# A change to a kernel

A Trainium2 kernel in Tile for eight cores. Each change is traced through the code before it is run; then its result is given, and at the end why.

## The inputs

From the reference program:

~~~python
kernel_name = 'mk_flamingo_gated_d1_seqx_r4_aeed24'
~~~

The reference program's inputs, by name, type and shape, before any split over the cores:

~~~text
x: bfloat16 [16, 256, 256]
ctx_1024: bfloat16 [16, 256, 256]
g_xattn: bfloat16 [1]
g_ffn: bfloat16 [1]
L0_xattn_w_q: bfloat16 [256, 256]
L0_xattn_b_q: bfloat16 [256]
L0_xattn_w_k: bfloat16 [256, 256]
L0_xattn_b_k: bfloat16 [256]
L0_xattn_w_v: bfloat16 [256, 256]
L0_xattn_b_v: bfloat16 [256]
L0_xattn_w_o: bfloat16 [256, 256]
L0_xattn_b_o: bfloat16 [256]
L0_ffn_conf_w: bfloat16 [8, 256]
L0_ffn_conf_b: bfloat16 [8]
L0_ffn_gate_w: bfloat16 [8, 1024, 256]
L0_ffn_up_w: bfloat16 [8, 1024, 256]
L0_ffn_down_w: bfloat16 [8, 256, 1024]
L0_ffn_wealth: bfloat16 [8]
~~~

## The kernel

This version passes the check below.

~~~python
import concourse.bass as bass
import concourse.tile as tile
from concourse import dve_ops, mybir
from concourse.libnrt import PhysicalAddress
from concourse.replica_groups import get_dma_mask_from_physical, logical_to_physical_core_id
BF = mybir.dt.bfloat16
F16 = mybir.dt.float16
F32 = mybir.dt.float32
I32 = mybir.dt.int32
U32 = mybir.dt.uint32
ALU = mybir.AluOpType
ACTF = mybir.ActivationFunctionType
AX = mybir.AxisListType
PSUM = bass.MemoryType.PSUM
ENGS = [mybir.EngineType.PE, mybir.EngineType.Activation, mybir.EngineType.DVE]
GROUPS = [list(range(8))]
ALL8 = ("core_a", "core_b", "hbm")
def input_shard_spec():
    return {
        "x": (ALL8, None, None),
        "ctx_1024": (ALL8, None, None),
        "L0_ffn_gate_w": (None, ALL8, None),
        "L0_ffn_up_w": (None, ALL8, None),
        "L0_ffn_down_w": (None, None, ALL8),
    }
def kernel(tc, ins, outs):
    nc = tc.nc
    from contextlib import ExitStack
    with ExitStack() as es:
        sb = es.enter_context(tc.tile_pool(name="sb", bufs=1))
        es.enter_context(tc.manual_schedule(engines=set(ENGS) | {mybir.EngineType.Pool}))
        yes = [sb.tile([128, 2, 512], BF, name=f"ye{i}") for i in range(3)]
        identf = sb.tile([128, 128], F32, name="identf")
        ident = sb.tile([128, 128], BF, name="ident")
        nc.gpsimd.memset(identf[:], 0.0)
        nc.gpsimd.affine_select(out=identf[:], in_=identf[:], compare_op=ALU.not_equal, fill=1.0, base=0, pattern=[[-1, 128]], channel_multiplier=1)
        nc.gpsimd.tensor_copy(out=ident[:], in_=identf[:])
        es1 = es.enter_context(ExitStack())
        p1 = es1.enter_context(tc.tile_pool(name="p1", bufs=1))
        wk = es1.enter_context(tc.tile_pool(name="wk", bufs=2))
        def row(ap):
            return ap.rearrange("(o n) -> o n", o=1)
        x_sb = sb.tile([128, 4, 256], BF, name="x_sb")
        ctx_sb = p1.tile([128, 4, 256], BF, name="ctx_sb")
        wnat = {n: p1.tile([128, 2, 256], BF, name=f"wnat_{n}") for n in "qkvo"}
        gate_sb = p1.tile([128, 8, 256], BF, name="gate_sb")
        up_sb = p1.tile([128, 8, 256], BF, name="up_sb")
        down_sb = p1.tile([128, 8, 2, 128], BF, name="down_sb")
        def load_w(eng, n):
            eng.dma_start(out=wnat[n][:], in_=ins[f"L0_xattn_w_{n}"][:].rearrange("(o p) d -> p o d", p=128))
        nc.sync.dma_start(out=x_sb[:], in_=ins["x"][:].rearrange("b (t p) d -> p (b t) d", p=128))
        nc.scalar.dma_start(out=ctx_sb[:], in_=ins["ctx_1024"][:].rearrange("b (t p) d -> p (b t) d", p=128))
        load_w(nc.sync, "q")
        load_w(nc.scalar, "k")
        misc = sb.tile([1, 32], BF, name="misc")
        nc.vector.memset(misc[:], 0.0)
        conf_sb = sb.tile([8, 256], BF, name="conf_sb")
        brow = {}
        for n in ("q", "k"):
            brow[n] = sb.tile([1, 16, 32], BF, name=f"brow_{n}")
            nc.vector.memset(brow[n][:], 0.0)
            if n == "k":
                nc.vector.memset(brow[n][:, :, 16:17], 1.0)
            nc.sync.dma_start(out=brow[n][:, :, 0:16], in_=row(ins[f"L0_xattn_b_{n}"][:]).rearrange("o (h d) -> o h d", d=16))
        table = sb.tile([1, 2], F32, name="table")
        nc.vector.memset(table[:], 0.0)
        nc.scalar.activation(out=table[:, 1:2], in_=table[:, 0:1], func=ACTF.Exp)
        load_w(nc.scalar, "v")
        nc.sync.dma_start(out=conf_sb[:], in_=ins["L0_ffn_conf_w"][:])
        nc.sync.dma_start(out=misc[:, 0:1], in_=row(ins["g_xattn"][:]))
        nc.sync.dma_start(out=misc[:, 1:2], in_=row(ins["g_ffn"][:]))
        nc.sync.dma_start(out=misc[:, 8:16], in_=row(ins["L0_ffn_conf_b"][:]))
        nc.sync.dma_start(out=misc[:, 16:24], in_=row(ins["L0_ffn_wealth"][:]))
        bocol = sb.tile([128, 2], BF, name="bocol")
        nc.sync.dma_start(out=bocol[:], in_=ins["L0_xattn_b_o"][:].rearrange("(c p) -> p c", p=128))
        brow["o"] = sb.tile([1, 1, 256], BF, name="brow_o")
        nc.sync.dma_start(out=brow["o"][:, 0, :], in_=row(ins["L0_xattn_b_o"][:]))
        ball = p1.tile([128, 1, 256], BF, name="ball")
        nc.sync.dma_start(out=ball[:, 0, :], in_=row(ins["L0_xattn_b_v"][:]).to_broadcast([128, 256]))
        load_w(nc.sync, "o")
        nc.scalar.dma_start(out=gate_sb[:], in_=ins["L0_ffn_gate_w"][:].rearrange("e p d -> p e d"))
        nc.sync.dma_start(out=up_sb[:], in_=ins["L0_ffn_up_w"][:].rearrange("e p d -> p e d"))
        nc.sync.dma_start(out=down_sb[:], in_=ins["L0_ffn_down_w"][:].rearrange("e (o p) i -> p e o i", p=128))
        ones = sb.tile([1, 128], BF, name="ones")
        nc.vector.memset(ones[:], 1.0)
        onesf = sb.tile([1, 128], F32, name="onesf")
        nc.vector.memset(onesf[:], 1.0)
        mhalf = sb.tile([128, 2], F32, name="mhalf")
        nc.vector.memset(mhalf[:], -0.5)
        wT = {}
        for n in ("q", "k"):
            wT[n] = p1.tile([128, 2, 16, 32], BF, name=f"wT_{n}")
            nc.vector.memset(wT[n][:], 0.0)
        va, mpad = [], []
        for b in range(2):
            mpad.append(p1.tile([128, 2, 16, 32], BF, name=f"mpad{b}"))
            nc.gpsimd.memset(mpad[b][:], 0.0)
        iota8 = sb.tile([128, 2, 2, 8], F32, name="iota8")
        pre = sb.tile([128, 2, 3, 16], F32, name="pre")
        slots = sb.tile([128, 512], F16, name="slots")
        onesb = sb.tile([128, 128], BF, name="onesb")
        tri = sb.tile([128, 128], BF, name="tri")
        for b in range(2):
            va.append(p1.tile([128, 2, 16, 17], BF, name=f"va{b}"))
        def late_constants():
            for b in range(2):
                nc.gpsimd.memset(va[b][:, :, :, 16:17], 1.0)
            nc.gpsimd.iota(iota8[:], pattern=[[0, 2], [0, 2], [1, 8]], base=0, channel_multiplier=0, allow_small_or_imprecise_dtypes=True)
            nc.gpsimd.memset(pre[:], 0.0)
            nc.gpsimd.iota(slots[:], pattern=[[1, 512]], base=1, channel_multiplier=0, allow_small_or_imprecise_dtypes=True)
            nc.gpsimd.memset(onesb[:], 1.0)
            nc.gpsimd.affine_select(out=tri[:], in_=onesb[:], compare_op=ALU.is_gt, fill=0.0, base=0, pattern=[[1, 128]], channel_multiplier=-1)
            for t_ in yes:
                nc.gpsimd.memset(t_[:], 0.0)
        all_w = [sb.tile([128, 8, 768], BF, name=f"all_w{e}") for e in range(8)]
        with tc.tile_pool(name="ps1", bufs=1, space=PSUM) as ps:
            def pE(shape=(128, 512), dt=F32):
                return ps.tile(list(shape), dt, name="pE", tag="E", bufs=4)
            def pM():
                return ps.tile([128, 2, 256], F32, name="pM", tag="M", bufs=3)
            bank = ps.tile([128, 512], F32, name="bank", tag="P", bufs=1)
            def ln_stats(src):
                st = wk.tile([128, 2, 6], F32, name="ln_st", tag="ln_st")
                mv = wk.tile([128, 2, 2], F32, name="ln_mv", tag="ln_mv")
                rs = wk.tile([128, 2], F32, name="ln_rs", tag="ln_rs")
                for i in range(2):
                    nc.vector.bn_stats(out=st[:, i, :], in_=src[:, i, :])
                for i in range(2):
                    nc.vector.bn_aggr(out=mv[:, i, :], in_=st[:, i, :])
                nc.vector.tensor_scalar(rs[:], mv[:, :, 1], 1e-5, None, ALU.add)
                nc.gpsimd.tensor_tensor(out=rs[:], in0=rs[:], in1=mhalf[:], op=ALU.pow)
                return mv, rs
            def turn_tokens(dst, src, b):
                pt = pE((128, 2, 256), BF)
                for qt in range(2):
                    for ib in range(2):
                        nc.tensor.transpose(pt[:, ib, qt * 128:(qt + 1) * 128], src[:, 2 * b + qt, ib * 128:(ib + 1) * 128], ident[:])
                nc.scalar.copy(out=dst[:, :, b * 256:(b + 1) * 256], in_=pt[:])
            def turn_w(n, pt):
                for ib in range(2):
                    for ob in range(2):
                        nc.tensor.transpose(pt[:, ib, ob * 128:(ob + 1) * 128], wnat[n][:, ob, ib * 128:(ib + 1) * 128], ident[:])
                if n in ("q", "k"):
                    nc.vector.tensor_copy(out=wT[n][:, :, :, 0:16], in_=pt[:].rearrange("p i (h d) -> p i h d", d=16))
                else:
                    wT[n] = p1.tile([128, 2, 256], BF, name=f"wT_{n}")
                    nc.scalar.copy(out=wT[n][:], in_=pt[:])
            xn = p1.tile([128, 4, 256], BF, name="xn")
            xT = p1.tile([128, 2, 512], BF, name="xT")
            xnT = p1.tile([128, 2, 512], BF, name="xnT")
            ctxT = p1.tile([128, 2, 512], BF, name="ctxT")
            qp = p1.tile([128, 4, 512], BF, name="qp")
            kp = p1.tile([128, 4, 512], BF, name="kp")
            def heat(n, where=None):
                where = bank[:, 384:512] if where is None else where[:, 0, 0:128]
                for _ in range(n):
                    nc.tensor.matmul(where, lhsT=ident[:], rhs=ident[:], start=True, stop=True)
            stats = {0: ln_stats(x_sb[:, 0:2, :])}
            def norm(b, eng=nc.vector):
                mv, rs = stats[b]
                for i in range(2):
                    eng.tensor_scalar(xn[:, 2 * b + i, :], x_sb[:, 2 * b + i, :], mv[:, i, 0:1], rs[:, i:i + 1], ALU.subtract, ALU.mult)
            heat(24)
            turn_tokens(ctxT, ctx_sb, 0)
            norm(0)
            turn_w("q", pE((128, 2, 256), BF))
            turn_w("k", pE((128, 2, 256), BF))
            turn_tokens(ctxT, ctx_sb, 1)
            pcol = pE((128, 8))
            for i, n in enumerate(("q", "k")):
                for g in range(4):
                    nc.tensor.matmul(pcol[:, i * 4 + g:i * 4 + g + 1], lhsT=brow[n][:, g * 4:(g + 1) * 4, :].rearrange("p h d -> p (h d)"), rhs=ones[:, 0:1], start=True, stop=True)
            bcol = sb.tile([128, 8], F32, name="bcol")
            nc.vector.tensor_scalar(bcol[:, 0:4], pcol[:, 0:4], 0.25, None, ALU.mult)
            nc.vector.tensor_copy(out=bcol[:, 4:8], in_=pcol[:, 4:8])
            def proj(n, g, b):
                pe = pE((128, 256))
                bt = slice(b * 256, (b + 1) * 256)
                src, dst, i = (xnT, qp, g) if n == "q" else (ctxT, kp, 4 + g)
                for ib in range(2):
                    nc.tensor.matmul(pe[:], lhsT=wT[n][:, ib, g * 4:(g + 1) * 4, :].rearrange("p h d -> p (h d)"), rhs=src[:, ib, bt], start=(ib == 0), stop=(ib == 1))
                nc.scalar.activation(out=dst[:, g, bt], in_=pe[:], func=ACTF.Identity, bias=bcol[:, i:i + 1], scale=0.25 if n == "q" else 1.0)
            stats[1] = ln_stats(x_sb[:, 2:4, :])
            norm(1, nc.gpsimd)
            late_constants()
            turn_tokens(xnT, xn, 0)
            proj("k", 0, 0)
            heat(5)
            proj("q", 0, 0)
            turn_w("v", pE((128, 2, 256), BF))
            heat(5)
            def both(g, b):
                return lambda: (proj("k", g, b), proj("q", g, b))
            def proj_v(b):
                pv = pE((128, 2, 256))
                for kt in range(2):
                    for ib in range(2):
                        nc.tensor.matmul(pv[:, kt, :], lhsT=ctxT[:, ib, b * 256 + kt * 128:b * 256 + (kt + 1) * 128], rhs=wT["v"][:, ib, :], start=(ib == 0), stop=(ib == 1))
                return lambda: nc.vector.tensor_tensor(out=va[b][:, :, :, 0:16], in0=pv[:].rearrange("p t (h d) -> p t h d", d=16),
                                        in1=ball[:].to_broadcast([128, 2, 256]).rearrange("p t (h d) -> p t h d", d=16), op=ALU.add)
            my_w = [(p1 if e < 4 else sb).tile([128, 768], BF, name=f"my_w{e}") for e in range(8)]
            def turn_expert(e, copy, late=False):
                pt = pE((128, 768), BF)
                for ib in range(2):
                    nc.tensor.transpose(pt[:, ib * 128:(ib + 1) * 128], gate_sb[:, e, ib * 128:(ib + 1) * 128], ident[:])
                for ib in range(2):
                    nc.tensor.transpose(pt[:, 256 + ib * 128:256 + (ib + 1) * 128], up_sb[:, e, ib * 128:(ib + 1) * 128], ident[:])
                for ib in range(2):
                    nc.tensor.transpose(pt[:, 512 + ib * 128:512 + (ib + 1) * 128], down_sb[:, e, ib, :], ident[:])
                evac = lambda: copy(out=my_w[e][:], in_=pt[:])
                return evac if late else evac()
            early = {}
            mpads, pms, qas, pxs, pas, atts = {}, {}, {}, {}, {}, {}
            def at(i):
                return i // 4, i % 4, slice((i // 4) * 256, (i // 4 + 1) * 256)
            def scores(i, jp):
                b, g, bq = at(i)
                for j in (2 * jp, 2 * jp + 1):
                    if (i, j) not in pms:
                        pms[i, j] = pM()
                for qt in range(2):
                    for j in (2 * jp, 2 * jp + 1):
                        r = slice(32 * j, 32 * j + 32)
                        nc.tensor.matmul(pms[i, j][:, qt, :], lhsT=qp[r, g, b * 256 + qt * 128:b * 256 + (qt + 1) * 128], rhs=kp[r, g, bq], start=True, stop=True)
            def rowmax(i, j):
                b, g, bq = at(i)
                nc.vector.tensor_reduce(out=mpad[b][:, :, g * 4 + j, 16:17].rearrange("p t o -> p (t o)"), in_=pms.pop((i, j))[:], axis=AX.X, op=ALU.max, negate=True)
            def turn_max(i):
                b, g, bq = at(i)
                mt = bank[:, 272:400].bitcast(BF)
                for qt in range(2):
                    nc.tensor.transpose(mt[:, qt * 128:(qt + 1) * 128], mpad[b][:, qt, g * 4:(g + 1) * 4, :].rearrange("p h d -> p (h d)"), ident[:])
                qas[i] = mt
            def shift_q(i):
                b, g, bq = at(i)
                mt = qas[i]
                qas[i] = wk.tile([128, 256], BF, name="qa", tag="qa")
                nc.vector.tensor_tensor(out=qas[i][:], in0=mt, in1=qp[:, g, bq], op=ALU.add)
            def exps(i, jp):
                b, g, bq = at(i)
                pes = {j: early.pop((i, j), None) or pE((128, 2, 256)) for j in (2 * jp, 2 * jp + 1)}
                for kb in range(2):
                    for j in pes:
                        r = slice(32 * j, 32 * j + 32)
                        nc.tensor.matmul(pes[j][:, kb, :], lhsT=kp[r, g, b * 256 + kb * 128:b * 256 + (kb + 1) * 128], rhs=qas[i][r, :], start=True, stop=True)
                for j in pes:
                    pxs[i, j] = wk.tile([128, 2, 256], BF, name="pexp", tag="pexp", bufs=8)
                    nc.scalar.activation(out=pxs[i, j][:], in_=pes[j][:], func=ACTF.Exp)
            def weighted(i):
                b, g, bq = at(i)
                if g % 2 == 0:
                    pas[i // 2] = bank[:, 0:272].rearrange("p (q a h d) -> p q a h d", a=2, q=2, h=4)
                pa = pas[i // 2]
                for j in range(4):
                    px = pxs.pop((i, j))
                    for qt in range(2):
                        for kb in range(2):
                            nc.tensor.matmul(pa[:, qt, g % 2, j, :], lhsT=px[:, kb, qt * 128:(qt + 1) * 128], rhs=va[b][:, kb, g * 4 + j, :], start=(kb == 0), stop=(kb == 1))
            def normalise(i):
                b, g, bq = at(i)
                pa = pas[i // 2]
                if g == 1:
                    atts[b] = p1.tile([128, 2, 256], BF, name=f"att{b}")
                rc = wk.tile([128, 2, 8, 1], F32, name="rc", tag="rc")
                pa = pa.rearrange("p q a h d -> p q (a h) d")
                nc.vector.reciprocal(out=rc[:], in_=pa[:, :, :, 16:17])
                nc.vector.tensor_tensor(
                    out=atts[b][:, :, (g - 1) * 64:(g + 1) * 64].rearrange("p q (h d) -> p q h d", d=16),
                    in0=pa[:, :, :, 0:16], in1=rc[:].to_broadcast([128, 2, 8, 16]), op=ALU.mult)
            cst = {}
            def split3(src, n):
                parts = sb.tile([128, 3, 2, 8], BF, name=f"{n}_parts")
                rest = sb.tile([128, 2, 8], F32, name=f"{n}_rest")
                nc.gpsimd.tensor_copy(out=parts[:, 0], in_=src)
                nc.gpsimd.tensor_tensor(out=rest[:], in0=src, in1=parts[:, 0], op=ALU.subtract)
                nc.gpsimd.tensor_copy(out=parts[:, 1], in_=rest[:])
                nc.gpsimd.tensor_tensor(out=parts[:, 2], in0=rest[:], in1=parts[:, 1], op=ALU.subtract)
                return parts
            def prep0():
                miscf = sb.tile([1, 32], F32, name="miscf")
                nc.scalar.copy(out=miscf[:], in_=misc[:])
                conf_f = sb.tile([8, 256], F32, name="conf_f")
                nm = sb.tile([8, 1], F32, name="nm")
                nc.scalar.activation(out=conf_f[:], in_=conf_sb[:], func=ACTF.Copy, accum_out=nm[:])
                nc.gpsimd.tensor_scalar(nm[:], nm[:], 1.0 / 256.0, None, ALU.mult)
                nc.gpsimd.tensor_scalar(conf_f[:], conf_f[:], nm[:], None, ALU.subtract)
                cst.update(miscf=miscf, conf_f=conf_f)
            def prep12():
                both_p = pE((128, 48))
                nc.tensor.matmul(both_p[:, 0:32], lhsT=onesf[:], rhs=cst["miscf"][:], start=True, stop=True)
                for ib in range(2):
                    nc.tensor.transpose(both_p[:, 32 + ib * 8:40 + ib * 8], cst["conf_f"][:, ib * 128:(ib + 1) * 128], identf[0:8, 0:8])
                confT = sb.tile([128, 2, 8], F32, name="confT")
                nc.scalar.copy(out=confT[:], in_=both_p[:, 32:48].rearrange("p (i e) -> p i e", i=2))
                tg = sb.tile([128, 2], F32, name="tg")
                nc.scalar.activation(out=tg[:], in_=both_p[:, 0:2], func=ACTF.Tanh)
                cbw = sb.tile([128, 2, 8], F32, name="cbw")
                nc.scalar.copy(out=cbw[:, 0, :], in_=both_p[:, 8:16])
                nc.scalar.activation(out=cbw[:, 1, :], in_=both_p[:, 16:24], func=ACTF.Copy, scale=0.5)
                cst.update(tg=tg, cbw=cbw, confp=split3(confT[:], "conf"))
            def prep3x():
                pw = pE((128, 5, 8))
                for t in range(4):
                    for i, (ib, n) in enumerate((ib, n) for ib in range(2) for n in range(3)):
                        nc.tensor.matmul(pw[:, t, :], lhsT=xT[:, ib, t * 128:(t + 1) * 128], rhs=cst["confp"][:, n, ib, :], start=(i == 0), stop=(i == 5))
                for i, (ib, n) in enumerate((ib, n) for ib in range(2) for n in range(3)):
                    nc.tensor.matmul(pw[:, 4, :], lhsT=bocol[:, ib:ib + 1].to_broadcast([128, 128]), rhs=cst["confp"][:, n, ib, :], start=(i == 0), stop=(i == 5))
                lx = sb.tile([128, 4, 8], F32, name="lx")
                nc.scalar.copy(out=lx[:], in_=pw[:, 0:4, :])
                lb = sb.tile([128, 1, 8], F32, name="lb")
                nc.scalar.activation(out=lb[:, 0, :], in_=pw[:, 4, :], func=ACTF.Copy, scale=cst["tg"][:, 0:1])
                nc.gpsimd.tensor_tensor(out=lx[:], in0=lx[:], in1=lb[:].to_broadcast([128, 4, 8]), op=ALU.add)
                cst.update(lx=lx)
            def prep3w():
                pw = pE((128, 2, 8))
                for db in range(2):
                    for i, (ob, n) in enumerate((ob, n) for ob in range(2) for n in range(3)):
                        nc.tensor.matmul(pw[:, db, :], lhsT=wnat["o"][:, ob, db * 128:(db + 1) * 128], rhs=cst["confp"][:, n, ob, :], start=(i == 0), stop=(i == 5))
                lw = sb.tile([128, 2, 8], F32, name="lw")
                nc.scalar.copy(out=lw[:], in_=pw[:])
                cst.update(wcp=split3(lw[:], "wc"))
            def prep4():
                turn_w("o", pE((128, 2, 256), BF))
            x1 = sb.tile([128, 4, 256], F32, name="x1")
            xb = sb.tile([128, 4, 256], BF, name="xb")
            w12 = sb.tile([128, 4, 2], F32, name="w12")
            oh = sb.tile([128, 4, 2, 8], BF, name="oh")
            sel = sb.tile([128, 4, 8], BF, name="sel")
            warm = sb.tile([128, 2], F32, name="warm")
            aTs, lns, tops, dws, pts = {}, {}, {}, {}, {}
            def out0(b, halves=(0, 1)):
                if halves[0] == 0:
                    pts[b] = pE((128, 2, 256), BF)
                    aTs[b] = wk.tile([128, 2, 256], BF, name="aT", tag="aT")
                for ib in halves:
                    for qt in range(2):
                        nc.tensor.transpose(pts[b][:, ib, qt * 128:(qt + 1) * 128], atts[b][:, qt, ib * 128:(ib + 1) * 128], ident[:])
                nc.scalar.copy(out=aTs[b][:, halves[0]:halves[-1] + 1], in_=pts[b][:, halves[0]:halves[-1] + 1])
            def out1(b):
                po = pM()
                nc.tensor.matmul(po[:], lhsT=ones[:], rhs=brow["o"][:].to_broadcast([1, 2, 256]), start=True, stop=False)
                def rest():
                    for qt in range(2):
                        for ib in range(2):
                            nc.tensor.matmul(po[:, qt, :], lhsT=aTs[b][:, ib, qt * 128:(qt + 1) * 128], rhs=wT["o"][:, ib, :], start=False, stop=(qt == 1 and ib == 1))
                    yield
                    for t in range(2):
                        nc.vector.scalar_tensor_tensor(out=x1[:, 2 * b + t, :], in0=po[:, t, :], scalar=cst["tg"][:, 0:1], in1=x_sb[:, 2 * b + t, :], op0=ALU.mult, op1=ALU.add)
                        yield
                    st = wk.tile([128, 2, 6], F32, name="ln_st", tag="ln_st")
                    mv = wk.tile([128, 2, 2], F32, name="ln_mv", tag="ln_mv")
                    rs = wk.tile([128, 2], F32, name="ln_rs", tag="ln_rs")
                    lns[b] = mv, rs
                    for t in range(2):
                        nc.vector.bn_stats(out=st[:, t, :], in_=x1[:, 2 * b + t, :])
                        yield
                    for t in range(2):
                        nc.vector.bn_aggr(out=mv[:, t, :], in_=st[:, t, :])
                    yield
                    nc.vector.tensor_scalar(rs[:], mv[:, :, 1], 1e-5, None, ALU.add)
                    nc.gpsimd.tensor_tensor(out=rs[:], in0=rs[:], in1=mhalf[:], op=ALU.pow)
                return rest()
            def out2a(b):
                tg, cbw, lx = cst["tg"], cst["cbw"], cst["lx"]
                ts = slice(2 * b, 2 * b + 2)
                pl = ps.tile([128, 2, 8], F32, name="pl", tag="M", bufs=3)
                for i in range(2):
                    for m, (ib, n) in enumerate((ib, n) for ib in range(2) for n in range(3)):
                        nc.tensor.matmul(pl[:, i, :], lhsT=aTs[b][:, ib, i * 128:(i + 1) * 128], rhs=cst["wcp"][:, n, ib, :], start=(m == 0), stop=(m == 5))
                bids = wk.tile([128, 2, 8], F32, name="bids", tag="bids")
                tops[b] = bids
                def rest():
                    nc.vector.scalar_tensor_tensor(out=bids[:], in0=pl[:], scalar=tg[:, 0:1], in1=lx[:, ts, :], op0=ALU.mult, op1=ALU.add)
                    yield
                    mv, rs = lns[b]
                    for i in range(2):
                        nc.vector.scalar_tensor_tensor(out=bids[:, i, :], in0=bids[:, i, :], scalar=rs[:, i:i + 1], in1=cbw[:, 0, :], op0=ALU.mult, op1=ALU.add)
                    nc.scalar.activation(out=bids[:], in_=bids[:], func=ACTF.Tanh, scale=0.5)
                    if b == 0:
                        second_norm(b, nc.gpsimd, (0, 1))
                    else:
                        second_norm(b, nc.vector, (0,))
                return rest()
            def second_norm(b, eng, which):
                mv, rs = lns[b]
                for i in which:
                    eng.tensor_scalar(xb[:, 2 * b + i, :], x1[:, 2 * b + i, :], mv[:, i, 0:1], rs[:, i:i + 1], ALU.subtract, ALU.mult)
            def out3(b):
                tg, cbw = cst["tg"], cst["cbw"]
                bids = tops[b]
                ts = slice(2 * b, 2 * b + 2)
                nc.vector.scalar_tensor_tensor(out=bids[:], in0=bids[:], scalar=1.0, in1=cbw[:, 1:2, :].to_broadcast([128, 2, 8]), op0=ALU.add, op1=ALU.mult)
                yield
                top = wk.tile([128, 2, 8], F32, name="top", tag="top")
                idx = wk.tile([128, 2, 8], U32, name="idx", tag="idx")
                for i in range(2):
                    nc.vector.max(out=top[:, i, :], in_=bids[:, i, :])
                yield
                for i in range(2):
                    nc.vector.max_index(out=idx[:, i, :], in_max=top[:, i, :], in_values=bids[:, i, :])
                yield
                idxf = wk.tile([128, 2, 2, 1], F32, name="idxf", tag="idxf")
                nc.vector.tensor_copy(out=idxf[:], in_=idx[:, :, 0:2].rearrange("p t (k o) -> p t k o", o=1))
                yield
                nc.vector.tensor_tensor(out=oh[:, ts], in0=iota8[:], in1=idxf[:].to_broadcast([128, 2, 2, 8]), op=ALU.is_equal)
                yield
                nc.vector.tensor_tensor(out=sel[:, ts, :], in0=oh[:, ts, 0, :], in1=oh[:, ts, 1, :], op=ALU.add)
                dw = dws[b] = sb.tile([128, 2, 1], F32, name=f"dw{b}")
                nc.vector.tensor_tensor(out=dw[:], in0=top[:, :, 1:2], in1=top[:, :, 0:1], op=ALU.subtract)
                nc.scalar.activation(out=dw[:], in_=dw[:], func=ACTF.Exp)
                if b == 1:
                    second_norm(b, nc.vector, (1,))
                    nc.scalar.activation(out=warm[:], in_=dw[:, :, 0], func=ACTF.Silu)
            def weights(b):
                ts = slice(2 * b, 2 * b + 2)
                dw = dws[b]
                one = wk.tile([128, 2, 1], F32, name="one", tag="one")
                nc.gpsimd.memset(one[:], -1.0)
                nc.gpsimd.tensor_scalar(w12[:, ts, 0:1], dw[:], 1.0, None, ALU.add)
                nc.gpsimd.tensor_tensor(out=w12[:, ts, 0:1], in0=w12[:, ts, 0:1], in1=one[:], op=ALU.pow)
                nc.gpsimd.tensor_tensor(out=w12[:, ts, 1:2], in0=dw[:], in1=w12[:, ts, 0:1], op=ALU.mult)
                nc.gpsimd.tensor_scalar(w12[:, ts, :], w12[:, ts, :], cst["tg"][:, 1:2], None, ALU.mult)
            rk = sb.tile([128, 4, 8], F32, name="rk")
            pos = sb.tile([128, 4, 2], F32, name="pos")
            ns = sb.tile([128, 4, 8], I32, name="ns")
            cnt = sb.tile([128, 2, 8], F32, name="cnt")
            base = sb.tile([128, 2, 1, 8], F32, name="base")
            def rank(b):
                ts = slice(2 * b, 2 * b + 2)
                pn = pE((128, 2, 8))
                for t in range(2):
                    nc.tensor.matmul(pn[:, 1, :], lhsT=onesb[:], rhs=sel[:, 2 * b + t, :], start=(t == 0), stop=(t == 1))
                for t in range(2 * b + 2):
                    nc.tensor.matmul(pn[:, 0, :], lhsT=onesb[:], rhs=sel[:, t, :], start=(t == 0), stop=(t == 2 * b + 1))
                prk = pM()[:, 0, 0:16].rearrange("p (t e) -> p t e", e=8)
                nc.tensor.matmul(prk, lhsT=tri[:], rhs=sel[:, ts, :], start=True, stop=False)
                for t in range(2 * b):
                    nc.tensor.matmul(prk, lhsT=onesb[:], rhs=sel[:, t:t + 1, :].to_broadcast([128, 2, 8]), start=False, stop=False)
                nc.tensor.matmul(prk[:, 1, :], lhsT=onesb[:], rhs=sel[:, 2 * b, :], start=False, stop=True)
                if b == 1:
                    nc.vector.tensor_scalar(ns[:, 0, :], pn[:, 0, :], 1.0, None, ALU.max)
                nc.vector.scalar_tensor_tensor(out=rk[:, ts, :], in0=prk, scalar=1.0, in1=sel[:, ts, :], op0=ALU.add, op1=ALU.mult)
                nc.vector.tensor_copy(out=pre[:, b, 0, 8:16], in_=pn[:, 1, :])
            def place(b):
                add = lambda o, i, j: nc.gpsimd.tensor_tensor(out=o, in0=i, in1=j, op=ALU.add)
                add(pre[:, b, 1, 8:16], pre[:, b, 0, 7:15], pre[:, b, 0, 6:14])
                add(pre[:, b, 2, 8:16], pre[:, b, 1, 8:16], pre[:, b, 1, 6:14])
                add(base[:, b, 0, :], pre[:, b, 2, 8:16], pre[:, b, 2, 4:12])
                nc.gpsimd.tensor_copy(out=ns[:, 2 + b, :], in_=base[:, b, 0, :])
                if b == 0:
                    nc.gpsimd.tensor_copy(out=ns[:, 1, :], in_=pre[:, 0, 0, 8:16])
            def spots(b):
                ts = slice(2 * b, 2 * b + 2)
                add = lambda o, i, j: nc.gpsimd.tensor_tensor(out=o, in0=i, in1=j, op=ALU.add)
                if b == 1:
                    nc.gpsimd.tensor_tensor(out=base[:, 1, 0, :], in0=base[:, 1, 0, :], in1=pre[:, 0, 0, 8:16], op=ALU.subtract)
                pl = wk.tile([128, 2, 1, 8], F32, name="pl", tag="pl")
                prod = wk.tile([128, 2, 2, 8], F32, name="prod", tag="prod")
                add(pl[:, :, 0, :], rk[:, ts, :], base[:, b].to_broadcast([128, 2, 8]))
                nc.gpsimd.tensor_tensor(out=prod[:], in0=oh[:, ts], in1=pl[:].to_broadcast([128, 2, 2, 8]), op=ALU.mult)
                for i in (4, 2, 1):
                    add(prod[:, :, :, 0:i], prod[:, :, :, 0:i], prod[:, :, :, i:2 * i])
                nc.gpsimd.tensor_copy(out=pos[:, ts, :], in_=prod[:, :, :, 0])
            wselT = [sb.tile([128, 4, 256], BF, name=f"wselT{b}") for b in range(2)]
            halves = {}
            def weigh(b, t, k):
                if k == 0:
                    halves[b, t] = sb.tile([128, 2, 512], BF, name=f"half{b}{t}")
                nc.vector.tensor_scalar(halves[b, t][:, k, :], slots[:], pos[:, 2 * b + t, k:k + 1], w12[:, 2 * b + t, k:k + 1], ALU.is_equal, ALU.mult)
            def turn(b, c, pt):
                for t in range(2):
                    for k in range(2):
                        nc.tensor.matmul(pt[:, t * 128:(t + 1) * 128], lhsT=halves[b, t][:, k, c * 128:(c + 1) * 128], rhs=ident[:], start=(k == 0), stop=(k == 1))
                nc.scalar.copy(out=wselT[b][:, c, :], in_=pt[:])
            comm = ExitStack()
            def run(*streams):
                streams = list(streams)
                while streams:
                    for g in list(streams):
                        if next(g, streams) is streams:
                            streams.remove(g)
            def start():
                cst["cc"] = comm.enter_context(tc.collective(replica_groups=GROUPS, shared_outs=[w[:] for w in all_w], sems=8))
            def send(k):
                cc = cst["cc"]
                inc = cc.remote_dma_broadcast_einops(all_w[k][:], my_w[k][:], remote_sem=cc.sems[k], repeat="R p f -> S p R f")
                cc.wait_inc(cc.sems[k], inc, acquire=[all_w[k][:]])
            def expert(e):
                return lambda: turn_expert(e, nc.scalar.copy)
            scores(0, 0)
            rowmax(0, 0)
            both(1, 0)()
            heat(5)
            scores(0, 1)
            rowmax(0, 1)
            both(2, 0)()
            rowmax(0, 2)
            scores(1, 0)
            rowmax(0, 3)
            turn_max(0)
            rowmax(1, 0)
            heat(3)
            prep0()
            def one(n, g, b):
                return lambda: proj(n, g, b)
            fills = {
                0: ([one("k", 3, 0)], [one("q", 3, 0), lambda: turn_tokens(xnT, xn, 1)]),
                1: ([one("k", 0, 1)], [one("q", 0, 1), prep12]),
                2: ([one("k", 1, 1)], [one("q", 1, 1), lambda: turn_tokens(xT, x_sb, 0)]),
                3: ([one("k", 2, 1)], [one("q", 2, 1), lambda: turn_tokens(xT, x_sb, 1)]),
                4: ([one("k", 3, 1)], [one("q", 3, 1), lambda: out0(0)]),
                5: ([expert(0), start, lambda: send(0)], [prep3x, prep4]),
                6: ([lambda: cst.update(x1_0=out1(0)), lambda: next(cst["x1_0"])], [prep3w, expert(1), lambda: send(1)]),
            }
            for i in range(7):
                shift_q(i)
                scores(i + 1, 1)
                exps(i, 0)
                rowmax(i + 1, 1)
                if i > 0:
                    weighted(i - 1)
                if i in (0, 4):
                    add_v = proj_v(i // 4)
                early[i, 2] = pE((128, 2, 256))
                heat(4, early[i, 2])
                rowmax(i + 1, 2)
                if i > 0 and i % 2 == 0:
                    normalise(i - 1)
                exps(i, 1)
                if i < 6:
                    scores(i + 2, 0)
                rowmax(i + 1, 3)
                if i in (0, 4):
                    add_v()
                for f in fills[i][0]:
                    f()
                turn_max(i + 1)
                for f in fills[i][1]:
                    f()
                if i < 6:
                    pms[i + 2, 2] = pM()
                    heat(6, pms[i + 2, 2])
                if i < 6:
                    rowmax(i + 2, 0)
            shift_q(7)
            exps(7, 0)
            run(cst["x1_0"])
            weighted(6)
            exps(7, 1)
            bid0 = out2a(0)
            out0(1, (0,))
            x1_1 = out1(1)
            weighted(7)
            expert(2)()
            run(bid0)
            send(2)
            normalise(7)
            copy3 = turn_expert(3, nc.vector.tensor_copy, late=True)
            out0(1, (1,))
            copy3()
            send(3)
            next(x1_1)
            bid1 = out2a(1)
            for e in range(4, 7):
                expert(e)()
            run(x1_1, out3(0))
            next(bid1)
            rank(0)
            run(bid1)
            for e in range(4, 7):
                send(e)
            expert(7)()
            weights(0)
            place(0)
            spots(0)
            run(out3(1))
            send(7)
            comm.close()
            rank(1)
        why = "counts of 512 tokens, clamped to 1 or more, and their prefix sums"
        def load(ap, lim, engines):
            return nc.values_load_multi_w_load_instructions(ap, engines=engines, min_val=lim[0], max_val=lim[1], skip_runtime_bounds_check_because=why)[1]
        regs = {eng: [eng.shape_register(e) for e in range(8)] for eng in (nc.vector, nc.tensor, nc.scalar)}
        def sizes(e):
            num = load(ns[0:1, 0, e:e + 4], (1, 512), ENGS)
            for eng in regs:
                eng.move_shape(regs[eng][e:e + 4], [[(1, n)] for n in num])
        ps = es.enter_context(tc.tile_pool(name="ps2", bufs=1, space=PSUM, reuse_waits="tile"))
        yps = [ps.tile([128, 512], F32, name=f"yps{ob}", tag=f"y{ob}", bufs=1) for ob in range(2)]
        for ob in range(2):
            nc.tensor.matmul(yps[ob][:], lhsT=onesb[:], rhs=slots[:], start=True, stop=True)
        sizes(0)
        place(1)
        POOL = [mybir.EngineType.Pool]
        def offsets(e):
            return [list(load(ns[0:1, i, e:e + 4], (0, 512 if i > 1 else 256), POOL)) for i in (1, 2, 3)]
        n0, off0, off1 = offsets(0)
        spots(1)
        weights(1)
        es1.close()
        p2 = es.enter_context(tc.tile_pool(name="p2", bufs=1, reuse_waits="tile"))
        w2 = es.enter_context(tc.tile_pool(name="w2", bufs=2, reuse_waits="tile"))
        yc = [[p2.tile([128, 768], BF, name=f"yc{b}{ob}") for ob in range(2)] for b in range(2)]
        picks, xgs = {}, {}
        def shaped(ap, eng, e):
            return ap.shape_from_register(regs[eng][e])
        def mark(e, which):
            if 0 in which:
                picks[e] = w2.tile([128, 4, 512], BF, name="picks", tag="picks", bufs=2)
            for t in which:
                nc.vector.tensor_scalar(shaped(picks[e][:, t, :], nc.vector, e), shaped(slots[:], nc.vector, e), rk[:, t, e:e + 1], None, ALU.is_equal)
        def gather(e):
            px = [ps.tile([128, 512], F32, name="px", tag=tg_, bufs=3) for tg_ in "gu"]
            xgs[e] = w2.tile([128, 2, 512], BF, name="xg", tag="xg", bufs=3)
            for ib in range(2):
                for t in range(4):
                    nc.tensor.matmul(shaped(px[ib][:], nc.tensor, e), lhsT=xb[:, t, ib * 128:(ib + 1) * 128], rhs=shaped(picks[e][:, t, :], nc.tensor, e), start=(t == 0), stop=(t == 3))
                if e == 0 and ib == 1:
                    sizes(4)
                if ib == 0:
                    nc.scalar.activation(out=shaped(xgs[e][:, 0, :], nc.scalar, e), in_=shaped(px[0][:], nc.scalar, e), func=ACTF.Copy)
                else:
                    nc.vector.tensor_copy(out=shaped(xgs[e][:, 1, :], nc.vector, e), in_=shaped(px[1][:], nc.vector, e))
        mark(0, range(4))
        gather(0)
        pend = []
        def down(e, r, h):
            for ob in range(2):
                nc.tensor.matmul(shaped(yps[ob][:], nc.tensor, e), lhsT=all_w[e][:, r, 512 + ob * 128:512 + (ob + 1) * 128], rhs=shaped(h[:], nc.tensor, e), start=(r == 0), stop=(r == 7))
            if r == 7 and e == 7:
                for b in range(2):
                    for ob in range(2):
                        n0_, o0, o1 = last[ob]
                        copy = (nc.vector.tensor_copy, nc.scalar.copy)[ob]
                        copy(out=yc[b][ob][:, bass.ds((o0, o1)[b], 256)], in_=yps[ob][:, bass.ds(n0_, 256) if b else slice(0, 256)])
            elif r == 7:
                ye = yes[e % 3]
                nc.scalar.activation(out=shaped(ye[:, 0, :], nc.scalar, e), in_=shaped(yps[0][:], nc.scalar, e), func=ACTF.Copy)
                nc.vector.tensor_copy(out=shaped(ye[:, 1, :], nc.vector, e), in_=shaped(yps[1][:], nc.vector, e))
                for ob in range(2):
                    nc.gpsimd.tensor_copy(out=yc[0][ob][:, bass.ds(off0[e], 256)], in_=ye[:, ob, 0:256])
                    nc.gpsimd.tensor_copy(out=yc[1][ob][:, bass.ds(off1[e], 256)], in_=ye[:, ob, bass.ds(n0[e], 256)])
        todo = [(b, t, k) for b in range(2) for t in range(2) for k in range(2)]
        weighs = dict(zip([(1, 1), (2, 1), (2, 3), (3, 1), (3, 3), (4, 1), (4, 3), (5, 1)], todo))
        turns = dict(zip([(5, 3), (5, 6), (6, 1), (6, 4), (6, 6), (7, 1), (7, 3), (7, 5)], [(b, c) for b in range(2) for c in range(4)]))
        for e in range(8):
            if e == 3:
                for old, new in zip((n0, off0, off1), offsets(4)):
                    old.extend(new)
            if e == 5:
                DVE_, ACT_ = [mybir.EngineType.DVE], [mybir.EngineType.Activation]
                last = [[load(ns[0:1, i, 7:8], (0, 512 if i > 1 else 256), q)[0] for i in (1, 2, 3)] for q in (DVE_, ACT_)]
            for r in range(8):
                pg = ps.tile([128, 512], F32, name="pg", tag="g", bufs=3)
                pu = ps.tile([128, 512], F32, name="pu", tag="u", bufs=3)
                for ib in range(2):
                    for half, acc in enumerate((pg, pu)):
                        nc.tensor.matmul(shaped(acc[:], nc.tensor, e), lhsT=all_w[e][:, r, half * 256 + ib * 128:half * 256 + (ib + 1) * 128], rhs=shaped(xgs[e][:, ib, :], nc.tensor, e), start=(ib == 0), stop=(ib == 1))
                sg = w2.tile([128, 512], BF, name="sg", tag="sg", bufs=4)
                nc.scalar.activation(out=shaped(sg[:], nc.scalar, e), in_=shaped(pg[:], nc.scalar, e), func=ACTF.Silu)
                h = w2.tile([128, 512], BF, name="h", tag="h", bufs=6)
                nc.vector.custom_op(dve_ops.TENSOR_MUL_SAT, out=shaped(h[:], nc.vector, e), in0=shaped(pu[:], nc.vector, e), in1=shaped(sg[:], nc.vector, e), s0=3e38, s1=-3e38)
                pend.append((e, r, h))
                keep = {2: 3, 3: 4, 4: 3}.get(r, 2)
                while len(pend) > keep:
                    down(*pend.pop(0))
                if e == 0 and r < 4:
                    mark(1, (r,))
                elif e < 6 and r >= 4:
                    mark(e + 2, (r - 4,))
                if r == 4 and e < 7:
                    gather(e + 1)
                if (e, r) in weighs:
                    weigh(*weighs[e, r])
                if (e, r) in turns:
                    b, c = turns[e, r]
                    turn(b, c, ps.tile([128, 256], F32, name="pwT", tag="g", bufs=3))
        while pend:
            down(*pend.pop(0))
        res = p2.tile([128, 4, 256], BF, name="res")
        yn = [p2.tile([128, 4, 256], BF, name=f"yn{b}") for b in range(2)]
        for b in range(2):
            for cp in range(2):
                pt = ps.tile([128, 2, 256], BF, name="pyn", tag="gu"[cp], bufs=3)
                for ob in range(2):
                    for c in range(2):
                        nc.tensor.transpose(pt[:, c, ob * 128:(ob + 1) * 128], yc[b][ob][:, (2 * cp + c) * 128:(2 * cp + c + 1) * 128], ident[:])
                (nc.scalar.copy if cp else nc.vector.tensor_copy)(out=yn[b][:, 2 * cp:2 * cp + 2, :], in_=pt[:])
        ov = outs[0][:].rearrange("(r q) (t p) d -> p q t r d", r=8, p=128)
        for q in range(4):
            b, t = q // 2, q % 2
            po = ps.tile([128, 256], F32, name="po", tag="gu"[t], bufs=3)
            for c in range(4):
                nc.tensor.matmul(po[:], lhsT=wselT[b][:, c, t * 128:(t + 1) * 128], rhs=yn[b][:, c, :], start=(c == 0), stop=(c == 3))
            nc.vector.tensor_tensor(out=res[:, q, :], in0=po[:], in1=x1[:, q, :], op=ALU.add)
            nc.sync.dma_start(out=ov[:, b, t, 0, :], in_=res[:, q, :])
        every = [all_w[q // 2][:].rearrange("p r c -> p (r c)")[:, 2048 * (q % 2):2048 * (q % 2) + 2048].rearrange("p (r d) -> p r d", d=256) for q in range(4)]
        with tc.collective(replica_groups=GROUPS, shared_outs=[w[:] for w in all_w[:2]], sems=4) as cc:
            for arm in tc.SwitchCoreId([mybir.EngineType.Pool], n=256):
                rank = arm.logical % 8
                first = arm.logical - rank
                phys = [logical_to_physical_core_id(first + r, arm.node_id_4, trn_type="TRN2") for r in range(8)]
                dst = PhysicalAddress.from_phys(phys[0])
                masks = [get_dma_mask_from_physical(p, phys[0]) for p in phys]
                if rank == 0:
                    cc.wait_entry_barrier(synchronizes=every)
                for q in range(4):
                    if rank == 0:
                        cc.wait_inc(cc.sems[q], sum(m.bit_count() for m in masks[1:]), acquire=[every[q]])
                    else:
                        cc.remote_dma(every[q][:, rank, :], res[:, q, :], remote_sem=cc.sems[q], pid=dst.pnc, routing_id=dst.rid, dma_engine_mask=masks[rank])
        for q in range(4):
            for h in range(2):
                (nc.sync, nc.scalar)[h].dma_start(out=ov[:, q // 2, q % 2, 1 + 4 * h:5 + 3 * h, :], in_=every[q][:, 1 + 4 * h:5 + 3 * h, :])
~~~

## The check

Each version is built for the chip and then run in the instruction-level simulator with its race detector on. The run must end, and the outputs must be finite and agree with the reference within bounds. A version can fail by a data race, a semaphore race, a deadlock, NaN or inf, wrong values, a read of memory that it has not written, or a refusal by the build. The simulator fills memory that was never written with NaN and refuses most reads of bytes that still belong to an earlier tile. Tile gives a tile its slot at its first write; tiles of one tag take their slots in the order in which the code first writes them, while other ready work may be reordered; a deadlock over slots is found when the kernel is built.

## Change 1, to the kernel above

~~~diff
--- before.py
+++ after.py
@@ -668,7 +668,7 @@
                     mark(1, (r,))
                 elif e < 6 and r >= 4:
                     mark(e + 2, (r - 4,))
-                if r == 4 and e < 7:
+                if r == 2 and e < 7:
                     gather(e + 1)
                 if (e, r) in weighs:
                     weigh(*weighs[e, r])
~~~

### Trace

1. The diff has one hunk. In the expert loop, `if r == 4 and e < 7: gather(e + 1)` becomes `if r == 2 and e < 7: gather(e + 1)`. It touches `picks` (tag `picks`, bufs=2), `xgs` (tag `xg`, bufs=3), PSUM tags `g` and `u` (3 bufs each), `xb` and the shape registers `regs`.

2. PSUM slots at the new place. Tags `g` and `u` hold 3 banks each and `yps` holds 2, 8 in all, unchanged. At r=2, `pg` and `pu` of r=2 have been written and read by the `Silu` activation and `custom_op`, both issued before `gather`. The two `px` tiles take the next slots of `g` and `u`, whose earlier users (r=0 for the first trip) have their readers already issued. Does PE wait on something queued behind it? No: each needed reader precedes the gather in the code, so no slot cycle appears.

3. `h` has bufs=6 and `pend` holds at most 3 after r=2 (`keep = {2: 3, 3: 4, 4: 3}`), and `down` pops come before `gather`. The held `h` tiles never exceed 5 with the new one. The move does not change these counts.

4. `xg` slots. `xgs[e+1]` takes the slot of `xgs[e-2]`, whose last reading matmul is at e-2, r=7. All such reads lie two experts back in PE's stream. That closes for e=2, slot of `xgs[0]`, and for e=6, slot of `xgs[4]`.

5. Registers. `gather(1)` uses `regs[...][1]`, set by `sizes(0)`, which covers experts 0 to 3. `gather(4)` runs at e=3 and uses register 4, set by `sizes(4)` inside `gather(0)`, before the loop. Both are set first.

6. Who writes `picks[e+1]` before its gather? For a middle trip, e=3: `gather(4)` at r=2 reads `picks[4][:, t, :]` for t=0..3. The writer is `elif e < 6 and r >= 4: mark(e + 2, (r - 4,))` at e=2, with r=4,5,6,7 writing t=0,1,2,3. All four precede the read. For e=6, `picks[7]` comes from e=5, r=4..7, also complete. For e=1, `picks[2]` comes from e=0, r=4..7, complete.

7. The first trip, e=0, is different. `picks[1]` is written by `if e == 0 and r < 4: mark(1, (r,))`: r=0 allocates the tile and writes t=0, r=1 writes t=1, r=2 writes t=2, r=3 writes t=3. At r=2 the order of the body is `mark(1, (2,))` and then `gather(1)`. The gather runs `for t in range(4)` with `rhs=shaped(picks[e][:, t, :], nc.tensor, e)`. Its fourth matmul, t=3, reads bytes 3072 to 4095 of the tile's 4096 B partition row, up to the expert's token count. `mark(1, (3,))` is issued only at r=3.

8. Could scheduling put the t=3 write first? The kernel enters `tc.manual_schedule` for PE, Activation, DVE and Pool, and dependencies come from traced access order, so the later write becomes a write after the read. The gather's matmul is not made to wait for it. No earlier line writes that slice: `mark(0, range(4))` wrote `picks[0]`, which has the other of two slots, and both are live in sequence. The previous slot holder is none within this tag.

9. What lies in those bytes? `w2` opens after `es1.close()` released `p1` and `wk`, so the region is either old phase-one data or memory that nothing wrote. Either way `picks[1]` never wrote them. The token count for expert 1 is at least 1 (`ALU.max` with 1.0), so the t=3 operand has at least one column and the read does occur.

10. Would something else fail before? The loop reaches this at e=0, r=2, after the collective exchange and `gather(0)`, all unchanged. A race is not the first symptom, since the later write by DVE is ordered after PE's read by the tile history. If the stale bytes were accepted, `xgs[1]` would carry wrong or NaN columns, later than the read itself.

11. Weighing: slots, registers and experts 2 to 7 close. The e=0 trip reads slice 3 of `picks[1]` one r-step before its only writer, on every schedule. The simulator is expected to refuse that read of bytes unwritten by this tile. NaN or wrong values would only be a downstream form of the same fault.

Verdict before the run: it reads memory that it has not written, or goes out of bounds (chance of passing: 3 in 100).

### Result

The version read memory that it had not written, or went out of bounds.

~~~text
concourse.bass_interp.WorkerFailure: Worker process crashed during simulation: 1 (exit code 1)
Worker 1 raised RuntimeError: Attempt to read data for sbuf tensor picks_1427 (id: 176) accessed memory that's potentially conflicting with
- wT_q_163 (line 92, id: 31)
~~~

## Trying a fix

Step 7 found this fault: picks_1427 (id: 176) is the tile of picks[1], whose slice 3 has no writer yet. The bytes still belong to wT_q_163 (line 92, id: 31). The repair must supply slices 2 and 3 before gather(1), keeping the gather at r == 2.

~~~diff
--- before.py
+++ after.py
@@ -665,6 +665,6 @@
                 while len(pend) > keep:
                     down(*pend.pop(0))
-                if e == 0 and r < 4:
-                    mark(1, (r,))
+                if e == 0 and r < 2:
+                    mark(1, (2 * r, 2 * r + 1))
                 elif e < 6 and r >= 4:
                     mark(e + 2, (r - 4,))
~~~

The same four writes of picks[1] now all stand at r=0 and r=1, before gather(1); r=0 still allocates the tile because its pair contains 0. Later experts already have complete marks. Tile counts stay the same, and picks[2] still takes its slot after gather(0). The remaining risk is a PSUM or h ordering problem of the earlier gather that the read hid, but every reader of a reused slot is already issued. Chance of passing: 93 in 100.

The patched version passed the check.

The run confirms that all four slices of `picks[1]` are marked before `gather(1)` and that no second fault stood behind the read; the patched version was not run on a chip. Only slice 3 was missing: in the changed code slice 2 was already marked before `gather(1)`, by `mark(1, (2,))` at r = 2, so the plan asked for more than was needed when it named slice 2. The patch cures the fault and keeps every `gather(e + 1)` of the loop at r == 2. It gives up part of the spread of the marks: slices 2 and 3 now stand on DVE ahead of the `custom_op` of r = 2. No other place needs mending.

## Why change 1 failed

The deciding rule is the check's refusal to read bytes that still belong to an earlier tile; the order of the marks and the gather comes from the code. Before the change, `if r == 4 and e < 7` kept `gather(1)` behind all four marks of the trips r = 0 to 3.

A chip would be harmed too by the code's order: the stale bytes would enter the sums of `xgs[1]` and the real block 3 would be missing. Not run.

The trace in hindsight. The forecast of the trace was right. Step 7 decided it by running the e = 0 trip and setting `mark(1, (3,))` against the gather at r = 2. Step 9 left open whether the bytes were old phase-one data or memory never written; the result settles it as bytes of `wT_q`. Step 8's view that the later write does not hold back the read fits the refusal. Steps 2 to 6, on slots, registers and the later experts, agree with the pass of the patched version, which keeps the gather at r = 2.

To carry over. When a consumer moves earlier in an unrolled loop, check the first trip separately if its producer is spread over trips under its own condition, and list which slices are written by then.
